# A change to a kernel

A Trainium2 kernel in Tile for eight cores. Each change is traced through the code before it is run; then its result is given, and at the end why.

## The inputs

From the reference program:

~~~python
kernel_name = 'mk_sandwich_d1_jaxref_r8_681cf9'
_drawn_inputs = setup_float32
def setup_float32(seed: int=0):
    np.random.seed(seed)
    _w = jnp.asarray
    def _L0_attn_setup():
        import jax, jax.numpy as jnp
        import numpy as np
        H = 16
        NB = 64
        NH = 6
        key = jax.random.key(0)
        k = jax.random.split(key, 6)
        E = 128
        B, S = (2, 256)
        return {'x': jax.random.normal(k[0], (B, S, E), jnp.float32), 'Wq': jax.random.normal(k[1], (E, E), jnp.float32) * E ** (-0.5), 'bq': jax.random.normal(k[2], (E,), jnp.float32) * 0.02, 'Wv': jax.random.normal(k[3], (E, E), jnp.float32) * E ** (-0.5), 'bv': jax.random.normal(k[4], (E,), jnp.float32) * 0.02, 'hyperplanes': jax.random.normal(k[5], (E // H + 1, NH), jnp.float32)}
    _L0_attn_in = _L0_attn_setup()
    def _L0_ffn_setup():
        import jax, jax.numpy as jnp
        import numpy as np
        D_IN, D_HID = (128, 512)
        def _ternary(key, shape):
            return jax.random.randint(key, shape, -1, 2).astype(jnp.float32)
        def _tlin(x, w, s):
            return jnp.einsum('bsi,oi->bso', x, w) * s
        key = jax.random.key(0)
        ks = jax.random.split(key, 12)
        inv = lambda fan: 1.0 / np.sqrt(fan).astype(np.float32)
        return {'x': jax.random.normal(ks[0], (4, 256, D_IN), dtype=jnp.float32), 'w1_w': _ternary(ks[1], (D_HID, D_IN)), 'w1_s': jax.random.uniform(ks[2], (D_HID,), dtype=jnp.float32) * inv(D_IN), 'w2_w': _ternary(ks[3], (D_HID, D_IN)), 'w2_s': jax.random.uniform(ks[4], (D_HID,), dtype=jnp.float32) * inv(D_IN), 'h1_w': _ternary(ks[5], (D_HID, D_HID)), 'h1_s': jax.random.uniform(ks[6], (D_HID,), dtype=jnp.float32) * inv(D_HID), 'h2_w': _ternary(ks[7], (D_HID, D_HID)), 'h2_s': jax.random.uniform(ks[8], (D_HID,), dtype=jnp.float32) * inv(D_HID), 'w3_w': _ternary(ks[9], (D_IN, D_HID)), 'w3_s': jax.random.uniform(ks[10], (D_IN,), dtype=jnp.float32) * inv(D_HID)}
    _L0_ffn_in = _L0_ffn_setup()
    _d = {'L0_attn_x': _L0_attn_in['x'], 'L0_attn_Wq': _L0_attn_in['Wq'], 'L0_attn_bq': _L0_attn_in['bq'], 'L0_attn_Wv': _L0_attn_in['Wv'], 'L0_attn_bv': _L0_attn_in['bv'], 'L0_attn_hyperplanes': _L0_attn_in['hyperplanes'], 'L0_ffn_w1_w': _L0_ffn_in['w1_w'], 'L0_ffn_w1_s': _L0_ffn_in['w1_s'], 'L0_ffn_w2_w': _L0_ffn_in['w2_w'], 'L0_ffn_w2_s': _L0_ffn_in['w2_s'], 'L0_ffn_h1_w': _L0_ffn_in['h1_w'], 'L0_ffn_h1_s': _L0_ffn_in['h1_s'], 'L0_ffn_h2_w': _L0_ffn_in['h2_w'], 'L0_ffn_h2_s': _L0_ffn_in['h2_s'], 'L0_ffn_w3_w': _L0_ffn_in['w3_w'], 'L0_ffn_w3_s': _L0_ffn_in['w3_s']}
    _x0 = _d['L0_attn_x']
    _d['L0_attn_x'] = jax.random.normal(jax.random.fold_in(jax.random.key(0), 1), (16, 512, 128), dtype=_x0.dtype)
    del _x0
    return _d
def setup_float32(seed=0):
    import zlib
    import numpy as np
    out = dict(_drawn_inputs(seed))
    spreads = {}
    factors = {'L0_attn_bv': 3.199}
    for name, (base, spread) in spreads.items():
        noise = np.random.default_rng([zlib.crc32(name.encode()), seed]).standard_normal(out[name].shape)
        drawn = base * np.exp(spread * noise) if base else spread * noise
        out[name] = jnp.asarray(drawn.astype(out[name].dtype))
    for name, factor in factors.items():
        out[name] = (out[name] * factor).astype(out[name].dtype)
    return out
def setup_inputs():
    return {k: jnp.asarray(v).astype(jnp.bfloat16) for k, v in setup_float32(0).items()}
~~~

## The kernel

This version passes the check below.

~~~python
import math
from concourse import mybir
import concourse.bass as bass
ALU = mybir.AluOpType
AF = mybir.ActivationFunctionType
AX = mybir.AxisListType
BF = mybir.dt.bfloat16
F32 = mybir.dt.float32
NB_ = 2
NT = 4
NH = 16
EPS = 1e-5
BETA = math.sqrt(62.0 / math.sqrt(128.0))
def input_shard_spec():
    return {"L0_attn_x": (("core_a", "core_b", "hbm"), None, None)}
def kernel(tc, ins, outs):
    nc = tc.nc
    x_in = ins["L0_attn_x"]
    out = outs[0]
    from contextlib import ExitStack
    with ExitStack() as st:
        cp = st.enter_context(tc.sbuf_pool(name="const", bufs=1))
        wp = st.enter_context(tc.sbuf_pool(name="work", bufs=2))
        pp = st.enter_context(tc.psum_pool(name="ps", bufs=1))
        dp = st.enter_context(tc.tile_pool(name="dram", bufs=1, space=bass.MemoryType.DRAM))
        def psS(dt=F32):
            return pp.tile([128, 512 if dt == F32 else 1024], dt, name="s", bufs=7)
        def psM(dt=F32):
            return pp.tile([128, 512 if dt == F32 else 1024], dt, name="m", bufs=1)
        nc.scalar.preload_act_table_set("natural_log_exp_and_others")
        x_sb = cp.tile([128, NB_, NT, 128], BF, name="x_sb")
        wqv = cp.tile([128, 2, 128], BF, name="wqv")
        nc.sync.dma_start(out=x_sb[:, 0], in_=x_in[0, :, :].rearrange("(p i) e -> p i e", i=NT))
        nc.scalar.dma_start(out=wqv[:, 0], in_=ins["L0_attn_Wq"][:, :])
        nc.sync.dma_start(out=wqv[:, 1], in_=ins["L0_attn_Wv"][:, :])
        hyp = cp.tile([9, 6], BF, name="hyp")
        bqc = cp.tile([128, 1], BF, name="bqc")
        bvB = cp.tile([128, 128], BF, name="bvB")
        nc.scalar.dma_start(out=hyp[:], in_=ins["L0_attn_hyperplanes"][:, :])
        nc.sync.dma_start(out=bqc[:], in_=ins["L0_attn_bq"][:].unsqueeze(1))
        nc.sync.dma_start(out=x_sb[:, 1], in_=x_in[1, :, :].rearrange("(p i) e -> p i e", i=NT))
        nc.sync.dma_start(out=bvB[:], in_=ins["L0_attn_bv"][:].partition_broadcast(128))
        ident = cp.tile([128, 128], BF, name="ident")
        nc.gpsimd.memset(ident[:], 0.0)
        nc.gpsimd.affine_select(out=ident[:], in_=ident[:], compare_op=ALU.not_equal, fill=1.0, base=0,
                                pattern=[[-1, 128]], channel_multiplier=1)
        id4 = ident[:].rearrange("p (r k) -> p r k", r=4)
        idg = ident[:].rearrange("p (d g r) -> p g r d", g=4, r=4)
        ones = cp.tile([128, 128], BF, name="ones")
        nc.vector.memset(ones[:], 1.0)
        x_w = cp.tile([128, 512], BF, name="x_w")
        nc.vector.memset(x_w[:], 0.0)
        cst = cp.tile([128, 8], F32, name="cst")
        for col, val in ((0, EPS), (1, math.log(BETA)), (2, 0.0), (3, -0.5)):
            nc.vector.memset(cst[:, col:col + 1], val)
        cmat = cp.tile([128, 128], BF, name="cmat")
        nc.vector.tensor_scalar(cmat[:], ident[:], -1.0 / 128.0, None, ALU.add)
        SelL = cp.tile([128, 2, 4, 4, 32], BF, name="SelL")
        SelR = cp.tile([128, 2, 4, 4, 32], BF, name="SelR")
        selm = cp.tile([16, 4, 4, 32], BF, name="selm")
        w6 = cp.tile([128, 6], BF, name="w6")
        Vp = cp.tile([128, NB_ * NT, NH, 32], BF, name="Vp")
        bm = cp.tile([128, 16], BF, name="bm")
        HB = cp.tile([128, 16, 6], BF, name="HB")
        pw = cp.tile([96, 16], BF, name="pw")
        thr = cp.tile([96, 1], F32, name="thr")
        bq = cp.tile([128, 1], F32, name="bq")
        lones = cp.tile([128, 1], F32, name="lones")
        hmask = cp.tile([128, 1], F32, name="hmask")
        selbv = cp.tile([128, 4, 4, 9], BF, name="selbv")
        wh = cp.tile([128, 256], BF, name="wh")
        wl = cp.tile([128, 128], BF, name="wl")
        rep8 = cp.tile([8, 8, 16], BF, name="rep8")
        perm = cp.tile([128, 8, 16], BF, name="perm")
        hrep = cp.tile([9, 16, 6], BF, name="hrep")
        O = cp.tile([128, NB_ * NT, 128], F32, name="O")
        x1 = cp.tile([128, NB_ * NT, 128], F32, name="x1")
        def consts_0():
            nc.vector.tensor_scalar(cmat[:], ident[:], -1.0 / 128.0, None, ALU.add)
            with nc.allow_low_precision(reason="one nonzero term"):
                nc.vector.tensor_reduce(out=bm[:], in_=ident[:].rearrange("p (d h) -> p h d", d=8), axis=AX.X, op=ALU.add)
            nc.vector.tensor_reduce(out=lones[:], in_=id4[:, :, 24:25], axis=AX.XY, op=ALU.add)
            nc.vector.tensor_reduce(out=hmask[:], in_=id4[:, :, 0:8], axis=AX.XY, op=ALU.add)
            nc.vector.tensor_scalar(hmask[:], hmask[:], 1.0 / 62.0, None, ALU.mult)
            nc.vector.tensor_copy(perm[:], ident[:].rearrange("p (h d) -> p d h", d=8))
            nc.vector.tensor_copy(rep8[:], ident[0:8, 0:8].unsqueeze(2).to_broadcast([8, 8, 16]))
            for n in range(6):
                nc.vector.memset(w6[:, n:n + 1], float(2 ** n))
            nc.gpsimd.memset(SelL[:], 0.0)
            pwt = cp.tile([96, 16, 6], BF, name="pwt")
            nc.gpsimd.tensor_tensor(pwt[:], ident[0:96, 0:96].rearrange("p (h n) -> p h n", n=6),
                                    w6[0:96].unsqueeze(1).to_broadcast([96, 16, 6]), ALU.mult)
            for c in (0, 1):
                nc.gpsimd.tensor_copy(SelL[:, 0, :, :, 8 * c:8 * c + 8], idg)
            nc.gpsimd.tensor_copy(SelL[:, 1, :, :, 16:24], idg)
            nc.gpsimd.memset(SelR[:], 0.0)
            for c in (0, 2):
                nc.gpsimd.tensor_copy(SelR[:, 0, :, :, 8 * c:8 * c + 8], idg)
            nc.gpsimd.tensor_copy(SelR[:, 1, :, :, 8:16], idg)
            nc.gpsimd.memset(selm[:], 0.0)
            nc.gpsimd.tensor_copy(selm[:, :, :, 24], ident[0:16, 0:16].rearrange("p (g r) -> p g r", g=4))
            nc.gpsimd.memset(one_row[:], 1.0)
            init_ones(0)
            init_ones(1)
            nc.gpsimd.memset(Vp[:, 0:NT], 0.0)
            nc.gpsimd.memset(Vp[:, 0:NT, :, 8:9], 1.0)
            return pwt
        def warm(n):
            ps = psM()
            for _ in range(n):
                nc.tensor.matmul(ps[:], lhsT=ones[:], rhs=x_w[:], start=True, stop=True)
        def consts_w():
            tp = psS(BF)
            for j in range(2):
                nc.tensor.transpose(tp[:, 128 * j:128 * j + 128], wqv[:, j], ident[:])
            wT = wp.tile([128, 256], BF, name="wT", bufs=1)
            nc.scalar.copy(wT[:, 0:128].rearrange("p (d h) -> p d h", d=8), tp[:, 0:128].rearrange("p (h d) -> p d h", d=8))
            nc.vector.tensor_copy(wT[:, 128:256], tp[:, 128:256])
            yield
            ps = psS()
            nc.tensor.matmul(ps[:, 0:256], lhsT=cmat[:], rhs=wT[:], start=True, stop=True)
            nc.scalar.copy(wh[:], ps[:, 0:256])
            yield
            nc.vector.tensor_tensor(wl[:], ps[:, 0:128], wh[:, 0:128], ALU.subtract)
        def consts_a():
            nc.vector.tensor_copy(hrep[:], hyp[:].unsqueeze(1).to_broadcast([9, 16, 6]))
            ps = psS()
            nc.tensor.matmul(ps[:, 0:6], lhsT=rep8[:].rearrange("p d h -> p (d h)"), rhs=hyp[0:8, :],
                             start=True, stop=True, skip_group_check=True)
            nc.tensor.matmul(ps[0:96, 6:7], lhsT=hrep[:].rearrange("p h n -> p (h n)"), rhs=ident[0:9, 8:9],
                             start=True, stop=True, skip_group_check=True)
            nc.vector.tensor_tensor(HB[:], bm[:].unsqueeze(2).to_broadcast([128, 16, 6]),
                                    ps[:, 0:6].unsqueeze(1).to_broadcast([128, 16, 6]), ALU.mult)
            nc.tensor.matmul(ps[:, 8:9], lhsT=perm[:].rearrange("p d h -> p (d h)"), rhs=bqc[:], start=True, stop=True, skip_group_check=True)
            nc.vector.tensor_scalar(bq[:], ps[:, 8:9], BETA, None, ALU.mult)
            nc.vector.tensor_scalar(thr[:], ps[0:96, 6:7], -BETA, None, ALU.mult)
        def consts_b():
            sb4 = selbv[:, :, :, 0:8]
            nc.gpsimd.tensor_tensor(sb4, bvB[:].rearrange("p (g r d) -> p g r d", g=4, r=4),
                                    id4[:, :, 8:9].unsqueeze(1).to_broadcast([128, 4, 4, 8]), ALU.mult)
            nc.gpsimd.tensor_tensor(sb4, sb4, id4[:, :, 0:8].unsqueeze(1).to_broadcast([128, 4, 4, 8]), ALU.add)
            nc.gpsimd.tensor_copy(selbv[:, :, :, 8], id4[:, :, 8].unsqueeze(1).to_broadcast([128, 4, 4]))
            nc.gpsimd.memset(Vp[:, NT:], 0.0)
            nc.gpsimd.memset(Vp[:, NT:, :, 8:9], 1.0)
        def layernorm_stats(src, nt, name, bias_col, use_pool=False):
            mv = wp.tile([128, nt, 2], F32, name=name + "mv")
            stt = wp.tile([128, nt, 6], F32, name=name + "st")
            for i in range(nt):
                nc.vector.bn_stats(stt[:, i], src(i))
            for i in range(nt):
                nc.vector.bn_aggr(mv[:, i], stt[:, i])
            rs = wp.tile([128, nt], F32, name=name + "rs")
            if use_pool:
                ve = wp.tile([128, nt], F32, name=name + "ve")
                nc.gpsimd.tensor_scalar(ve[:], mv[:, :, 1], EPS, None, ALU.add)
                nc.gpsimd.tensor_tensor(rs[:], ve[:], cst[:, 3:4].to_broadcast([128, nt]), ALU.pow)
            else:
                ln = wp.tile([128, nt], F32, name=name + "ln")
                nc.scalar.activation(ln[:], mv[:, :, 1], AF.Ln, bias=cst[:, 0:1])
                nc.scalar.activation(rs[:], ln[:], AF.Exp, bias=cst[:, bias_col:bias_col + 1], scale=-0.5)
            return mv, rs
        st_b = [dict(L=[None] * 4, R=[None] * 4, H=[None] * 4) for _ in range(NB_)]
        bk_dram = [dp.tile([16, 512], BF, name="bkd%d" % b) for b in range(NB_)]
        Lt = [cp.tile([128, 4, 512], BF, name="Lt%d" % b) for b in range(NB_)]
        Rt = [cp.tile([128, 4, 512], BF, name="Rt%d" % b) for b in range(NB_)]
        Ht = [cp.tile([128, 4, 512], BF, name="Ht%d" % b) for b in range(NB_)]
        one_row = cp.tile([16, 512], BF, name="one_row")
        dL = [dp.tile([32, 16, 512], BF, name="dL%d" % b) for b in range(NB_)]
        dR = [dp.tile([32, 16, 512], BF, name="dR%d" % b) for b in range(NB_)]
        dH = [dp.tile([32, 16, 512], BF, name="dH%d" % b) for b in range(NB_)]
        def evac_L(b, g, ps):
            nc.scalar.activation(Lt[b][:, g], ps[:], AF.Identity, bias=lones[:])
            nc.gpsimd.tensor_scalar(Ht[b][:, g], Lt[b][:, g], hmask[:], None, ALU.mult)
        def st_rows(dst, lo, src):
            nc.sync.dma_start(out=dst[lo:lo + 8].rearrange("d h f -> (d h) f"), in_=src[:])
        def ld_rows(t, n, src, g0):
            for r in range(4):
                nc.sync.dma_start(out=t[32 * r:32 * r + n, g0:4], in_=src[:].rearrange("k (g r) f -> r k g f", r=4)[r, :, g0:4])
        def init_ones(b):
            nc.sync.dma_start(out=dL[b][24], in_=one_row[:])
            for t, lo in ((dL[b], 25), (dR[b], 25), (dH[b], 8)):
                nc.sync.dma_start(out=t[lo:32].rearrange("k h f -> h k f"), in_=x_w[0:16, :].unsqueeze(1).to_broadcast([16, 32 - lo, 512]))
        def mm_R(b, g, ps):
            S = st_b[b]
            nc.tensor.matmul(ps[:], lhsT=SelR[:, 0, g].rearrange("p r k -> p (r k)"), rhs=S["HI"][:], start=True, stop=False)
            nc.tensor.matmul(ps[:], lhsT=SelR[:, 1, g].rearrange("p r k -> p (r k)"), rhs=S["LO"][:], start=False, stop=False)
        def end_R(b, g, ps):
            nc.tensor.matmul(ps[:], lhsT=selm[:, g].rearrange("p r k -> p (r k)"), rhs=st_b[b]["mrow"][:], start=False, stop=True)
            nc.scalar.copy(Rt[b][:, g], ps[:])
        def prep(b):
            S = st_b[b]
            first = b == 0
            tp = psS(BF)
            for i in range(NT):
                nc.tensor.transpose(tp[:, 128 * i:128 * i + 128], x_sb[:, b, i], ident[:])
            xT = wp.tile([128, 512], BF, name="xT")
            nc.scalar.copy(xT[:], tp[:, 0:512])
            mv, rs = layernorm_stats(lambda i: x_sb[:, b, i], NT, "l1", 1)
            yield
            dg = wp.tile([128, 2, NT, 128], BF, name="dg", bufs=1)
            rsh = wp.tile([128, NT], BF, name="rsh")
            rsl = wp.tile([128, NT], F32, name="rsl")
            nc.vector.tensor_copy(rsh[:], rs[:])
            for i in range(NT):
                nc.vector.tensor_scalar(dg[:, 0, i], ident[:], rs[:, i:i + 1], None, ALU.mult)
            nc.vector.tensor_tensor(rsl[:], rs[:], rsh[:], ALU.subtract)
            for i in range(NT):
                nc.vector.tensor_scalar(dg[:, 1, i], ident[:], rsl[:, i:i + 1], None, ALU.mult)
            yield
            pr = psS()
            nc.tensor.matmul(pr[:], lhsT=wh[:, 0:128], rhs=xT[:], start=True, stop=False)
            nc.tensor.matmul(pr[:], lhsT=wl[:], rhs=xT[:], start=False, stop=True)
            rb_ps = psS()
            for k in range(2):
                nc.tensor.matmul(rb_ps[:], lhsT=ones[:], rhs=dg[:, k].rearrange("p t e -> p (t e)"), start=(k == 0), stop=(k == 1))
            prs = wp.tile([128, 512], F32, name="prs", bufs=1)
            nc.scalar.copy(prs[:], pr[:])
            yield
            Pf = wp.tile([128, 512], F32, name="Pf", bufs=1)
            nc.vector.tensor_tensor(Pf[:], prs[:], rb_ps[:], ALU.mult)
            HI = cp.tile([128, 512], BF, name="HI%d" % b)
            LO = cp.tile([128, 512], BF, name="LO%d" % b)
            S["HI"], S["LO"] = HI, LO
            nc.scalar.activation(HI[:], Pf[:], AF.Identity, bias=bq[:])
            yield
            nc.vector.scalar_tensor_tensor(LO[:], Pf[:], bq[:], HI[:], ALU.add, ALU.subtract)
            bp = psS()
            nc.tensor.matmul(bp[0:96, :], lhsT=HB[:].rearrange("p h n -> p (h n)"), rhs=HI[:], start=True, stop=False)
            if first:
                Lps = psS()
                nc.tensor.matmul(Lps[:], lhsT=SelL[:, 0, 0].rearrange("p r k -> p (r k)"), rhs=HI[:], start=True, stop=False)
            nc.tensor.matmul(bp[0:96, :], lhsT=HB[:].rearrange("p h n -> p (h n)"), rhs=LO[:], start=False, stop=True)
            if first:
                nc.tensor.matmul(Lps[:], lhsT=SelL[:, 1, 0].rearrange("p r k -> p (r k)"), rhs=LO[:], start=False, stop=True)
            pm = wp.tile([128, 2], F32, name="pm")
            nc.vector.tensor_reduce(out=pm[:, 0:1], in_=HI[:], axis=AX.X, op=ALU.max)
            g0 = 1 if first else 0
            st_rows(dL[b], 0, HI)
            st_rows(dL[b], 8, HI)
            st_rows(dL[b], 16, LO)
            ld_rows(Lt[b], 32, dL[b], g0)
            hd = wp.tile([128, 512], BF, name="hd", bufs=1)
            nc.gpsimd.tensor_scalar(hd[:], HI[:], 1.0 / 62.0, 1.0, ALU.mult, ALU.mult)
            st_rows(dH[b], 0, hd)
            ld_rows(Ht[b], 32, dH[b], g0)
            if first:
                evac_L(b, 0, Lps)
            sq = wp.tile([128, 512], BF, name="sq", bufs=1)
            nc.gpsimd.tensor_tensor(sq[:], HI[:], HI[:], ALU.mult)
            yield
            bits = wp.tile([96, 512], BF, name="bits")
            nc.vector.tensor_scalar(bits[:], bp[0:96, :], thr[:], None, ALU.is_ge)
            nc.vector.tensor_reduce(out=pm[:, 1:2], in_=HI[:], axis=AX.X, op=ALU.min)
            Bb = cp.tile([128, NH, 512], BF, name="big", bufs=2)
            S["Bb"] = Bb
            def bcast(hs):
                for h in hs:
                    ps = psS()
                    nc.tensor.matmul(ps[:], lhsT=pw[:, h:h + 1].to_broadcast([96, 128]), rhs=bits[:], start=True, stop=True)
                    nc.scalar.copy(Bb[:, h], ps[:])
            if first:
                bcast((0, 1))
            bt_ps = psS()
            for i in range(NT):
                nc.tensor.matmul(bt_ps[:, 16 * i:16 * i + 16], lhsT=bits[:, 128 * i:128 * i + 128], rhs=pw[:], start=(i == 0), stop=(i == 3), skip_group_check=True)
            bt = cp.tile([128, NT, 16], F32, name="bt%d" % b)
            nc.vector.tensor_copy(bt[:], bt_ps[:, 0:64].rearrange("p (t h) -> p t h", h=16))
            S["bt"] = bt
            yield
            c1 = wp.tile([128, 512], BF, name="c1", bufs=1)
            c2 = wp.tile([128, 512], BF, name="c2", bufs=1)
            nc.vector.tensor_scalar(c1[:], HI[:], pm[:, 0:1], None, ALU.mult)
            nc.vector.tensor_scalar(c2[:], HI[:], pm[:, 1:2], None, ALU.mult)
            nc.vector.tensor_tensor(c1[:], c1[:], c2[:], ALU.max)
            bk = psS()
            nc.tensor.matmul(bk[0:16, :], lhsT=pw[:], rhs=bits[:], start=True, stop=True)
            bkr = wp.tile([16, 512], BF, name="bkr")
            nc.scalar.copy(bkr[:], bk[0:16, :])
            nc.sync.dma_start(out=bk_dram[b][:], in_=bkr[:])
            for g in range(1 if first else 0, 4):
                nc.sync.dma_start(out=Bb[:, 4 * g:4 * g + 4], in_=bk_dram[b][4 * g:4 * g + 4, :].partition_broadcast(128))
            if first:
                bcast((2, 3))
            st_rows(dR[b], 0, HI)
            st_rows(dR[b], 8, LO)
            st_rows(dR[b], 16, HI)
            yield
            es = psS()
            ct = psS(BF)
            for i in range(NT):
                nc.tensor.transpose(ct[:, 128 * i:128 * i + 128], c1[:, 128 * i:128 * i + 128], ident[:])
            for i in range(NT):
                nc.tensor.matmul(es[:, 16 * i:16 * i + 16], lhsT=sq[:, 128 * i:128 * i + 128], rhs=bm[:], start=(i == 0), stop=(i == 3), skip_group_check=True)
            em = wp.tile([128, NT * 16], F32, name="em")
            em3 = em[:].rearrange("p (t h) -> p t h", t=4)
            nc.vector.tensor_reduce(out=em3, in_=ct[:, 0:512].rearrange("p (t d h) -> p t h d", t=4, d=8), axis=AX.X, op=ALU.max)
            nc.vector.tensor_tensor(em[:], em[:], es[:, 0:64], ALU.max)
            mn = wp.tile([128, NT, 16], BF, name="mn")
            nc.vector.tensor_scalar(mn[:].rearrange("p t h -> p (t h)"), em[:], -63.0 / 62.0, -5.0, ALU.mult, ALU.add)
            yield
            if first:
                Rps = psS()
                mm_R(b, 0, Rps)
            set_mrow(b, mn)
            if first:
                end_R(b, 0, Rps)
            nc.sync.dma_start(out=dR[b][24], in_=S["mrow"][:])
            ld_rows(Rt[b], 32, dR[b], g0)
            yield
            vps = psS()
            for i in range(NT):
                nc.tensor.matmul(vps[:, 128 * i:128 * i + 128], lhsT=xT[:, 128 * i:128 * i + 128], rhs=wh[:, 128:256], start=(i == 0), stop=(i == 3), skip_group_check=True)
            rsv = wp.tile([128, NT], F32, name="rsv")
            nc.vector.tensor_scalar(rsv[:], rs[:], 1.0 / BETA, None, ALU.mult)
            nc.vector.tensor_tensor(Vp[:, NT * b:NT * b + NT, :, 0:8], rsv[:].unsqueeze(2).unsqueeze(3).to_broadcast([128, NT, 16, 8]),
                                    vps[:].rearrange("p (t h d) -> p t h d", t=4, d=8), ALU.mult)
            yield
        def set_mrow(b, mn):
            mp = psS()
            for i in range(NT):
                nc.tensor.matmul(mp[0:16, 128 * i:128 * i + 128], lhsT=mn[:, i], rhs=ident[:], start=(i == 0), stop=(i == 3), skip_group_check=True)
            mrow = wp.tile([16, 512], BF, name="mrow")
            nc.scalar.copy(mrow[:], mp[0:16, :])
            st_b[b]["mrow"] = mrow
        OFF = (0, 512, 896, 1152)
        SYM = {(g, half): False for g in range(4) for half in range(2)}
        scur = {}
        mcur = {}
        Ecur = {}
        units = [(b, g, half, i) for b in range(NB_) for g in range(4) for i in range(NT) for half in range(2)]
        def do_s(u):
            if u >= len(units):
                return
            b, g, half, i = units[u]
            S = st_b[b]
            L = Lt[b][:, g]
            sym = SYM[g, half]
            c0 = 128 * i if sym else 0
            w = 512 - c0
            if sym and i == 0:
                for j in range(2):
                    mcur[b, g, half, j] = wp.tile([128, 1280], BF, name="M", bufs=6)
            sp = []
            for j in range(2):
                r = 2 * half + j
                rr = slice(32 * r, 32 * r + 32)
                ps = psS()
                nc.tensor.matmul(ps[:, 0:w], lhsT=L[rr, 128 * i:128 * i + 128], rhs=Ht[b][rr, g, c0:512], start=True, stop=True)
                sp.append(ps)
            for j in range(2):
                h = 4 * g + 2 * half + j
                dst = mcur[b, g, half, j][:, OFF[i]:OFF[i] + w] if sym else sp[j][:]
                nc.vector.scalar_tensor_tensor(dst, S["Bb"][:, h, c0:512], S["bt"][:, i, h:h + 1], sp[j][:, 0:w], ALU.is_equal, ALU.mult)
            scur[u] = sp
        def do_a(u):
            b, g, half, i = units[u]
            S = st_b[b]
            L, R = Lt[b][:, g], Rt[b][:, g]
            sym = SYM[g, half]
            A = [psS() for _ in range(2)] if sym else scur[u]
            for j in range(2):
                r = 2 * half + j
                rr = slice(32 * r, 32 * r + 32)
                nc.tensor.matmul(A[j][:], lhsT=L[rr, 128 * i:128 * i + 128], rhs=R[rr, :], start=sym, stop=not sym, skip_group_check=True)
            if sym:
                for j in range(2):
                    M = mcur[b, g, half, j]
                    for k in range(i):
                        o = OFF[k] + 128 * (i - k)
                        nc.tensor.matmul(A[j][:, 128 * k:128 * k + 128], lhsT=M[:, o:o + 128], rhs=ident[:], start=False, stop=False, skip_group_check=True)
                    nc.tensor.matmul(A[j][:, 128 * i:512], lhsT=ident[:], rhs=M[:, OFF[i]:OFF[i] + 512 - 128 * i], start=False, stop=True, skip_group_check=True)
            for j in range(2):
                E = wp.tile([128, 512], BF, name="E", bufs=24)
                nc.scalar.activation(E[:], A[j][:], AF.Exp)
                Ecur[b, g, i, 2 * half + j] = E
        otc = {}
        def av_part(b, g, i):
            if i == 0:
                otc[b, g] = psM()
            OT = otc[b, g]
            for r in range(4):
                nc.tensor.matmul(OT[32 * r:32 * r + 32, :], lhsT=Vp[:, NT * b + i, 4 * g + r, :], rhs=Ecur[b, g, i, r][:],
                                 start=(i == 0), stop=(i == NT - 1), skip_group_check=True)
        def av_end(b, g):
            OTs = wp.tile([128, 512], BF, name="OTs")
            nc.scalar.copy(OTs[:], otc[b, g][:])
            yield
            ot = psM()
            otv = ot[:].rearrange("p (t r k) -> p t r k", t=4, r=4)
            for i in range(NT):
                nc.tensor.matmul(otv[:, i, :, 0:9], lhsT=OTs[:, 128 * i:128 * i + 128], rhs=selbv[:, g], start=(i == 0), stop=(i == 3), skip_group_check=True)
            rec = wp.tile([128, NT, 4], F32, name="rec")
            nc.vector.reciprocal(rec[:], otv[:, :, :, 8])
            nc.vector.tensor_tensor(O[:, NT * b:NT * b + NT, 32 * g:32 * g + 32].rearrange("p t (r d) -> p t r d", d=8),
                                    otv[:, :, :, 0:8], rec[:].unsqueeze(3).to_broadcast([128, NT, 4, 8]), ALU.mult)
            yield
        xn2T = cp.tile([128, NB_, 512], BF, name="xn2T")
        def post_attn(b):
            bg = b == 0
            eng = nc.gpsimd if bg else nc.vector
            sl = slice(NT * b, NT * b + NT)
            def stats(src, name):
                stt = wp.tile([128, NT, 6], F32, name=name + "st")
                mv = wp.tile([128, NT, 2], F32, name=name + "mv")
                for i in range(NT):
                    nc.vector.bn_stats(stt[:, i], src[:, NT * b + i])
                    if i % 2 == 1:
                        yield
                for i in range(NT):
                    nc.vector.bn_aggr(mv[:, i], stt[:, i])
                yield
                ln = wp.tile([128, NT], F32, name=name + "ln")
                rs = wp.tile([128, NT], F32, name=name + "rs")
                nc.scalar.activation(ln[:], mv[:, :, 1], AF.Ln, bias=cst[:, 0:1])
                nc.scalar.activation(rs[:], ln[:], AF.Exp, bias=cst[:, 2:3], scale=-0.5)
                yield
                res[name] = (mv, rs)
            res = {}
            yield from stats(O, "l2")
            mv, rs = res["l2"]
            t = wp.tile([128, NT, 128], F32, name="lt")
            for i in range(NT):
                eng.tensor_scalar(t[:, i], O[:, NT * b + i], mv[:, i, 0:1], rs[:, i:i + 1], ALU.subtract, ALU.mult)
            eng.tensor_tensor(x1[:, sl], t[:], x_sb[:, b], ALU.add)
            for _ in range(4 if bg else 0):
                yield
            yield from stats(x1, "l3")
            mv, rs = res["l3"]
            xn = wp.tile([128, NT, 128], BF, name="xn2")
            for i in range(NT):
                eng.tensor_scalar(xn[:, i], x1[:, NT * b + i], mv[:, i, 0:1], rs[:, i:i + 1], ALU.subtract, ALU.mult)
            for _ in range(4 if bg else 0):
                yield
            tp = psS(BF)
            for i in range(NT):
                nc.tensor.transpose(tp[:, 128 * i:128 * i + 128], xn[:, i], ident[:])
            nc.scalar.copy(xn2T[:, b], tp[:, 0:512])
            yield
        w1T = cp.tile([128, 4, 128], BF, name="w1T")
        w2T = cp.tile([128, 4, 128], BF, name="w2T")
        h1T = cp.tile([128, 4, 512], BF, name="h1T")
        h2T = cp.tile([128, 4, 512], BF, name="h2T")
        w3T = cp.tile([128, 4, 128], BF, name="w3T")
        def prep_weights():
            nc.gpsimd.tensor_scalar(w3n[:], w3n[:], sc[:, 16:17], 1.0, ALU.mult, ALU.mult)
            tp = psS(BF)
            for m in range(4):
                nc.tensor.transpose(tp[:, 128 * m:128 * m + 128], w1n[:, m], ident[:])
                nc.tensor.transpose(tp[:, 512 + 128 * m:640 + 128 * m], w2n[:, m], ident[:])
            nc.scalar.copy(w1T[:].rearrange("p m o -> p (m o)"), tp[:, 0:512])
            nc.scalar.copy(w2T[:].rearrange("p m o -> p (m o)"), tp[:, 512:1024])
            yield
            for (src, dst) in ((h1n, h1T), (h2n, h2T)):
                for k2 in range(2):
                    tp = psS(BF)
                    for kk in range(2):
                        k = 2 * k2 + kk
                        for m in range(4):
                            nc.tensor.transpose(tp[:, 512 * kk + 128 * m:512 * kk + 128 * m + 128], src[:, m, 128 * k:128 * k + 128], ident[:])
                    nc.scalar.copy(dst[:, 2 * k2:2 * k2 + 2].rearrange("p k o -> p (k o)"), tp[:])
                    yield
            tp = psS(BF)
            for k in range(4):
                nc.tensor.transpose(tp[:, 128 * k:128 * k + 128], w3n[:, 128 * k:128 * k + 128], ident[:])
            nc.scalar.copy(w3T[:].rearrange("p k o -> p (k o)"), tp[:, 0:512])
        gT = cp.tile([128, 4, NB_, 512], BF, name="ff", bufs=2)
        h1o = cp.tile([128, 4, NB_, 512], BF, name="ff", bufs=2)
        h2o = cp.tile([128, 4, NB_, 512], BF, name="ff", bufs=2)
        yo = cp.tile([128, NB_ * NT, 128], BF, name="yo")
        def ffn_a(b):
            for m in range(4):
                ps = [psS()[:], psS()[:]]
                nc.tensor.matmul(ps[0], lhsT=w1T[:, m], rhs=xn2T[:, b], start=True, stop=True)
                nc.tensor.matmul(ps[1], lhsT=w2T[:, m], rhs=xn2T[:, b], start=True, stop=True)
                s = wp.tile([128, 512], BF, name="silu", bufs=3)
                nc.scalar.activation(s[:], ps[0], AF.Silu, scale=sc[:, m:m + 1])
                nc.vector.scalar_tensor_tensor(gT[:, m, b], ps[1], sc[:, 4 + m:5 + m], s[:], ALU.mult, ALU.mult)
        def ffn_h(src, wT, dst, sbase, b):
            for m2 in range(2):
                for mm in range(2):
                    ps = psS()
                    m = 2 * m2 + mm
                    for k in range(4):
                        nc.tensor.matmul(ps[:], lhsT=wT[:, k, 128 * m:128 * m + 128], rhs=src[:, k, b], start=(k == 0), stop=(k == 3))
                    nc.scalar.activation(dst[:, m, b], ps[:], AF.Gelu, scale=sc[:, sbase + m:sbase + m + 1])
        def ffn_out(b):
            ps = psS()
            for i in range(NT):
                for k in range(4):
                    nc.tensor.matmul(ps[:, 128 * i:128 * i + 128], lhsT=h2o[:, k, b, 128 * i:128 * i + 128], rhs=w3T[:, k],
                                     start=(i == 0 and k == 0), stop=(i == 3 and k == 3), skip_group_check=True)
            mv, rs = layernorm_stats(lambda i: ps[:, 128 * i:128 * i + 128], NT, "l4", 2, use_pool=True)
            t = wp.tile([128, NT, 128], F32, name="lt4")
            for i in range(NT):
                nc.vector.tensor_scalar(t[:, i], ps[:, 128 * i:128 * i + 128], mv[:, i, 0:1], rs[:, i:i + 1], ALU.subtract, ALU.mult)
            nc.vector.tensor_tensor(yo[:, NT * b:NT * b + NT], t[:], x1[:, NT * b:NT * b + NT], ALU.add)
        def drain(gen):
            for _ in gen:
                pass
        sc_b = cp.tile([128, 17], BF, name="sc_b")
        sc = cp.tile([128, 17], F32, name="sc")
        w1n = cp.tile([128, 4, 128], BF, name="w1n")
        w2n = cp.tile([128, 4, 128], BF, name="w2n")
        h1n = cp.tile([128, 4, 512], BF, name="h1n")
        h2n = cp.tile([128, 4, 512], BF, name="h2n")
        w3n = cp.tile([128, 512], BF, name="w3n")
        def load_weights():
            nc.sync.dma_start(out=w1n[:], in_=ins["L0_ffn_w1_w"][:, :].rearrange("(m p) i -> p m i", p=128))
            nc.sync.dma_start(out=w2n[:], in_=ins["L0_ffn_w2_w"][:, :].rearrange("(m p) i -> p m i", p=128))
            nc.sync.dma_start(out=h1n[:], in_=ins["L0_ffn_h1_w"][:, :].rearrange("(m p) i -> p m i", p=128))
            nc.sync.dma_start(out=h2n[:], in_=ins["L0_ffn_h2_w"][:, :].rearrange("(m p) i -> p m i", p=128))
            nc.sync.dma_start(out=w3n[:], in_=ins["L0_ffn_w3_w"][:, :])
            for k, n in enumerate(("w1_s", "w2_s", "h1_s", "h2_s")):
                nc.sync.dma_start(out=sc_b[:, 4 * k:4 * k + 4], in_=ins["L0_ffn_" + n][:].rearrange("(m p) -> p m", p=128))
            nc.sync.dma_start(out=sc_b[:, 16:17], in_=ins["L0_ffn_w3_s"][:].unsqueeze(1))
            nc.gpsimd.tensor_copy(sc[:], sc_b[:])
        ET = mybir.EngineType
        LA, AVLAG, WARM0, WARM1, WARM2 = 2, 2, 5, 2, 3
        with tc.manual_schedule(engines={ET.PE, ET.DVE, ET.Activation, ET.Pool, ET.SP}):
            pwt = consts_0()
            cw = consts_w()
            p0 = prep(0)
            p1 = prep(1)
            warm(WARM0)
            next(cw)
            next(p0)
            with nc.allow_low_precision(reason="one nonzero term"):
                nc.vector.tensor_reduce(out=pw[:], in_=pwt[:], axis=AX.X, op=ALU.add)
            next(cw)
            drain(cw)
            next(p0)
            consts_a()
            next(p0)
            next(p1)
            next(p0)
            warm(WARM1)
            next(p0)
            next(p1)
            next(p1)
            next(p0)
            next(p1)
            next(p0)
            next(p1)
            consts_b()
            next(p0)
            next(p1)
            warm(WARM2)
            do_s(0)
            next(p0)
            next(p0)
            next(p1)
            do_s(1)
            fifo = []
            def gsteps(fn, *args):
                fn(*args)
                yield
            fifo.insert(0, p1)
            fifo.append(gsteps(load_weights))
            avf, pst = [], []
            def misc():
                while fifo:
                    try:
                        next(fifo[0])
                        return
                    except StopIteration:
                        fifo.pop(0)
            avq = []
            for u in range(len(units)):
                do_s(u + LA)
                do_a(u)
                b, g, half, i = units[u]
                if avq and avq[0][0] <= u:
                    _, ab, ag, ai = avq.pop(0)
                    av_part(ab, ag, ai)
                    if ai == 3:
                        avf.append(av_end(ab, ag))
                        if ag == 3:
                            pst.append(post_attn(ab))
                if avf:
                    if next(avf[0], 1):
                        avf.pop(0)
                elif pst:
                    if next(pst[0], 1):
                        pst.pop(0)
                else:
                    misc()
                if half == 1:
                    avq.append((u + AVLAG, b, g, i))
                if u == 40:
                    fifo.append(prep_weights())
            for _, ab, ag, ai in avq:
                av_part(ab, ag, ai)
            drain(av_end(1, 3))
            for q in avf + pst:
                drain(q)
            drain(post_attn(1))
            while fifo:
                misc()
        for b in range(NB_):
            ffn_a(b)
        for b in range(NB_):
            ffn_h(gT, h1T, h1o, 8, b)
        for b in range(NB_):
            ffn_h(h1o, h2T, h2o, 12, b)
            ffn_out(b)
        every = cp.tile([128, 8, NB_ * NT * 128], BF, name="big", bufs=2)
        with tc.collective(replica_groups=[list(range(8))], shared_outs=[every[:]], sems=1) as cc:
            (recv,) = cc.sems
            inc = cc.remote_dma_broadcast_einops(every[:], yo[:].rearrange("p t e -> p (t e)"), remote_sem=recv, repeat="R p f -> S p R f")
            cc.wait_inc(recv, 16, acquire=[every[:]])
        ov = out[:, :, :].rearrange("(r b) (p i) e -> p r b i e", b=NB_, i=NT)
        ev = every[:].rearrange("p r (b i e) -> p r b i e", b=NB_, i=NT)
        for r in range(8):
            eng = nc.sync if r % 2 == 0 else nc.scalar
            eng.dma_start(out=ov[:, r].rearrange("p b i e -> p b (i e)"), in_=ev[:, r].rearrange("p b i e -> p b (i e)"))
~~~

## The check

Each version is built for the chip and then run in the instruction-level simulator with its race detector on. The run must end, and the outputs must be finite and agree with the reference within bounds. A version can fail by a data race, a semaphore race, a deadlock, NaN or inf, wrong values, a read of memory that it has not written, or a refusal by the build. The simulator fills memory that was never written with NaN and refuses most reads of bytes that still belong to an earlier tile. Tile gives a tile its slot at its first write; tiles of one tag take their slots in the order in which the code first writes them, while other ready work may be reordered; a deadlock over slots is found when the kernel is built.

## Change 1, to the kernel above

~~~diff
--- before.py
+++ after.py
@@ -66,6 +66,7 @@
         thr = cp.tile([96, 1], F32, name="thr")
         bq = cp.tile([128, 1], F32, name="bq")
         lones = cp.tile([128, 1], F32, name="lones")
+        mk8 = cp.tile([8, 4], BF, name="mk8")
         hmask = cp.tile([128, 1], F32, name="hmask")
         selbv = cp.tile([128, 4, 4, 9], BF, name="selbv")
         wh = cp.tile([128, 256], BF, name="wh")
@@ -82,6 +83,7 @@
             nc.vector.tensor_reduce(out=lones[:], in_=id4[:, :, 24:25], axis=AX.XY, op=ALU.add)
             nc.vector.tensor_reduce(out=hmask[:], in_=id4[:, :, 0:8], axis=AX.XY, op=ALU.add)
             nc.vector.tensor_scalar(hmask[:], hmask[:], 1.0 / 62.0, None, ALU.mult)
+            nc.vector.tensor_tensor(mk8[:], ident[0:8, 0:4], ident[0:8, 4:8], ALU.add)
             nc.vector.tensor_copy(perm[:], ident[:].rearrange("p (h d) -> p d h", d=8))
             nc.vector.tensor_copy(rep8[:], ident[0:8, 0:8].unsqueeze(2).to_broadcast([8, 8, 16]))
             for n in range(6):
@@ -197,22 +199,20 @@
             nc.scalar.copy(xT[:], tp[:, 0:512])
             mv, rs = layernorm_stats(lambda i: x_sb[:, b, i], NT, "l1", 1)
             yield
-            dg = wp.tile([128, 2, NT, 128], BF, name="dg", bufs=1)
-            rsh = wp.tile([128, NT], BF, name="rsh")
-            rsl = wp.tile([128, NT], F32, name="rsl")
-            nc.vector.tensor_copy(rsh[:], rs[:])
-            for i in range(NT):
-                nc.vector.tensor_scalar(dg[:, 0, i], ident[:], rs[:, i:i + 1], None, ALU.mult)
-            nc.vector.tensor_tensor(rsl[:], rs[:], rsh[:], ALU.subtract)
-            for i in range(NT):
-                nc.vector.tensor_scalar(dg[:, 1, i], ident[:], rsl[:, i:i + 1], None, ALU.mult)
+            rs8 = wp.tile([128, 8], BF, name="rs8")
+            nc.vector.tensor_copy(rs8[:, 0:4], rs[:])
+            nc.vector.tensor_tensor(rs8[:, 4:8], rs[:], rs8[:, 0:4], ALU.subtract)
+            rt = psS(BF)
+            nc.tensor.transpose(rt[0:8, 0:128], rs8[:], ident[:])
+            zr = wp.tile([8, NT, 128], BF, name="zr")
+            nc.vector.tensor_tensor(zr[:], mk8[:].unsqueeze(2).to_broadcast([8, NT, 128]),
+                                    rt[0:8, 0:128].unsqueeze(1).to_broadcast([8, NT, 128]), ALU.mult)
             yield
             pr = psS()
             nc.tensor.matmul(pr[:], lhsT=wh[:, 0:128], rhs=xT[:], start=True, stop=False)
             nc.tensor.matmul(pr[:], lhsT=wl[:], rhs=xT[:], start=False, stop=True)
             rb_ps = psS()
-            for k in range(2):
-                nc.tensor.matmul(rb_ps[:], lhsT=ones[:], rhs=dg[:, k].rearrange("p t e -> p (t e)"), start=(k == 0), stop=(k == 1))
+            nc.tensor.matmul(rb_ps[:], lhsT=ones[0:8, :], rhs=zr[:].rearrange("p t e -> p (t e)"), start=True, stop=True)
             prs = wp.tile([128, 512], F32, name="prs", bufs=1)
             nc.scalar.copy(prs[:], pr[:])
             yield
@@ -311,9 +311,9 @@
             for i in range(NT):
                 nc.tensor.matmul(vps[:, 128 * i:128 * i + 128], lhsT=xT[:, 128 * i:128 * i + 128], rhs=wh[:, 128:256], start=(i == 0), stop=(i == 3), skip_group_check=True)
             rsv = wp.tile([128, NT], F32, name="rsv")
-            nc.vector.tensor_scalar(rsv[:], rs[:], 1.0 / BETA, None, ALU.mult)
-            nc.vector.tensor_tensor(Vp[:, NT * b:NT * b + NT, :, 0:8], rsv[:].unsqueeze(2).unsqueeze(3).to_broadcast([128, NT, 16, 8]),
-                                    vps[:].rearrange("p (t h d) -> p t h d", t=4, d=8), ALU.mult)
+            nc.gpsimd.tensor_scalar(rsv[:], rs[:], 1.0 / BETA, 1.0, ALU.mult, ALU.mult)
+            for i in range(NT):
+                nc.scalar.activation(Vp[:, NT * b + i, :, 0:8], vps[:, 128 * i:128 * i + 128].rearrange("p (h d) -> p h d", d=8), AF.Copy, scale=rsv[:, i:i + 1])
             yield
         def set_mrow(b, mn):
             mp = psS()
@@ -389,10 +389,16 @@
             otv = ot[:].rearrange("p (t r k) -> p t r k", t=4, r=4)
             for i in range(NT):
                 nc.tensor.matmul(otv[:, i, :, 0:9], lhsT=OTs[:, 128 * i:128 * i + 128], rhs=selbv[:, g], start=(i == 0), stop=(i == 3), skip_group_check=True)
+            Og = O[:, NT * b:NT * b + NT, 32 * g:32 * g + 32].rearrange("p t (r d) -> p t r d", d=8)
             rec = wp.tile([128, NT, 4], F32, name="rec")
-            nc.vector.reciprocal(rec[:], otv[:, :, :, 8])
-            nc.vector.tensor_tensor(O[:, NT * b:NT * b + NT, 32 * g:32 * g + 32].rearrange("p t (r d) -> p t r d", d=8),
-                                    otv[:, :, :, 0:8], rec[:].unsqueeze(3).to_broadcast([128, NT, 4, 8]), ALU.mult)
+            if b == 1 and g == 3:
+                nc.vector.reciprocal(rec[:], otv[:, :, :, 8])
+                nc.vector.tensor_tensor(Og, otv[:, :, :, 0:8], rec[:].unsqueeze(3).to_broadcast([128, NT, 4, 8]), ALU.mult)
+            else:
+                ots = wp.tile([128, NT, 4, 8], F32, name="ots")
+                nc.vector.reciprocal(rec[:], otv[:, :, :, 8])
+                nc.scalar.copy(ots[:], otv[:, :, :, 0:8])
+                nc.gpsimd.tensor_tensor(Og, ots[:], rec[:].unsqueeze(3).to_broadcast([128, NT, 4, 8]), ALU.mult)
             yield
         xn2T = cp.tile([128, NB_, 512], BF, name="xn2T")
         def post_attn(b):
@@ -463,31 +469,33 @@
             for k in range(4):
                 nc.tensor.transpose(tp[:, 128 * k:128 * k + 128], w3n[:, 128 * k:128 * k + 128], ident[:])
             nc.scalar.copy(w3T[:].rearrange("p k o -> p (k o)"), tp[:, 0:512])
-        gT = cp.tile([128, 4, NB_, 512], BF, name="ff", bufs=2)
-        h1o = cp.tile([128, 4, NB_, 512], BF, name="ff", bufs=2)
-        h2o = cp.tile([128, 4, NB_, 512], BF, name="ff", bufs=2)
+        gT, h1o, h2o = [None] * 2, [None] * 2, [None] * 2
+        def ff():
+            return cp.tile([128, 4, 512], BF, name="ff", bufs=4)
         yo = cp.tile([128, NB_ * NT, 128], BF, name="yo")
         def ffn_a(b):
+            gT[b] = ff()
             for m in range(4):
                 ps = [psS()[:], psS()[:]]
                 nc.tensor.matmul(ps[0], lhsT=w1T[:, m], rhs=xn2T[:, b], start=True, stop=True)
                 nc.tensor.matmul(ps[1], lhsT=w2T[:, m], rhs=xn2T[:, b], start=True, stop=True)
                 s = wp.tile([128, 512], BF, name="silu", bufs=3)
                 nc.scalar.activation(s[:], ps[0], AF.Silu, scale=sc[:, m:m + 1])
-                nc.vector.scalar_tensor_tensor(gT[:, m, b], ps[1], sc[:, 4 + m:5 + m], s[:], ALU.mult, ALU.mult)
+                nc.vector.scalar_tensor_tensor(gT[b][:, m], ps[1], sc[:, 4 + m:5 + m], s[:], ALU.mult, ALU.mult)
         def ffn_h(src, wT, dst, sbase, b):
+            dst[b] = ff()
             for m2 in range(2):
                 for mm in range(2):
                     ps = psS()
                     m = 2 * m2 + mm
                     for k in range(4):
-                        nc.tensor.matmul(ps[:], lhsT=wT[:, k, 128 * m:128 * m + 128], rhs=src[:, k, b], start=(k == 0), stop=(k == 3))
-                    nc.scalar.activation(dst[:, m, b], ps[:], AF.Gelu, scale=sc[:, sbase + m:sbase + m + 1])
+                        nc.tensor.matmul(ps[:], lhsT=wT[:, k, 128 * m:128 * m + 128], rhs=src[b][:, k], start=(k == 0), stop=(k == 3))
+                    nc.scalar.activation(dst[b][:, m], ps[:], AF.Gelu, scale=sc[:, sbase + m:sbase + m + 1])
         def ffn_out(b):
             ps = psS()
             for i in range(NT):
                 for k in range(4):
-                    nc.tensor.matmul(ps[:, 128 * i:128 * i + 128], lhsT=h2o[:, k, b, 128 * i:128 * i + 128], rhs=w3T[:, k],
+                    nc.tensor.matmul(ps[:, 128 * i:128 * i + 128], lhsT=h2o[b][:, k, 128 * i:128 * i + 128], rhs=w3T[:, k],
                                      start=(i == 0 and k == 0), stop=(i == 3 and k == 3), skip_group_check=True)
             mv, rs = layernorm_stats(lambda i: ps[:, 128 * i:128 * i + 128], NT, "l4", 2, use_pool=True)
             t = wp.tile([128, NT, 128], F32, name="lt4")
@@ -544,17 +552,18 @@
             consts_b()
             next(p0)
             next(p1)
-            warm(WARM2)
             do_s(0)
             next(p0)
-            next(p0)
             next(p1)
             do_s(1)
+            next(p1)
+            next(p0)
+            next(p1)
+            next(p1)
             fifo = []
             def gsteps(fn, *args):
                 fn(*args)
                 yield
-            fifo.insert(0, p1)
             fifo.append(gsteps(load_weights))
             avf, pst = [], []
             def misc():
@@ -596,20 +605,21 @@
             drain(post_attn(1))
             while fifo:
                 misc()
+        ov = out[:, :, :].rearrange("(r b) (p i) e -> p r b i e", b=NB_, i=NT)
+        def gather(b):
+            every = cp.tile([128, NH, 512], BF, name="big", bufs=2)
+            ev = every[:, 0:8]
+            with tc.collective(replica_groups=[list(range(8))], shared_outs=[ev], sems=1) as cc:
+                (recv,) = cc.sems
+                cc.remote_dma_broadcast_einops(ev, yo[:, NT * b:NT * b + NT].rearrange("p t e -> p (t e)"), remote_sem=recv, repeat="R p f -> S p R f")
+                cc.wait_inc(recv, 16, acquire=[ev])
+            for k in range(4):
+                eng = nc.sync if k % 2 == 0 else nc.scalar
+                eng.dma_start(out=ov[:, 2 * k:2 * k + 2, b].rearrange("p r i e -> p r (i e)"), in_=every[:, 2 * k:2 * k + 2])
         for b in range(NB_):
             ffn_a(b)
         for b in range(NB_):
             ffn_h(gT, h1T, h1o, 8, b)
-        for b in range(NB_):
             ffn_h(h1o, h2T, h2o, 12, b)
             ffn_out(b)
-        every = cp.tile([128, 8, NB_ * NT * 128], BF, name="big", bufs=2)
-        with tc.collective(replica_groups=[list(range(8))], shared_outs=[every[:]], sems=1) as cc:
-            (recv,) = cc.sems
-            inc = cc.remote_dma_broadcast_einops(every[:], yo[:].rearrange("p t e -> p (t e)"), remote_sem=recv, repeat="R p f -> S p R f")
-            cc.wait_inc(recv, 16, acquire=[every[:]])
-        ov = out[:, :, :].rearrange("(r b) (p i) e -> p r b i e", b=NB_, i=NT)
-        ev = every[:].rearrange("p r (b i e) -> p r b i e", b=NB_, i=NT)
-        for r in range(8):
-            eng = nc.sync if r % 2 == 0 else nc.scalar
-            eng.dma_start(out=ov[:, r].rearrange("p b i e -> p b (i e)"), in_=ev[:, r].rearrange("p b i e -> p b (i e)"))
+            gather(b)
~~~

### Trace

1. The hunks in order.
   - `mk8`: a new [8,4] BF constant in `cp`, written in `consts_0`.
   - `prep` step 2: `dg`, `rsh`, `rsl` go. New are `rs8` [128,8], a transpose into an "s" PSUM tile `rt`, and `zr` [8,4,128]. Step 3 has one matmul with K=8.
   - `prep` step 10: `rsv` moves to Pool, and the `Vp` write moves to four ScalarE activations.
   - `av_end`: except at (1,3), PSUM goes to `ots` by ScalarE, and the product is formed on Pool.
   - `ff`: six [128,4,512] tiles over four slots.
   - Schedule: `warm(WARM2)` is removed; p0 step 10 and p1 steps 8 to 10 move.
   - Tail: two gathers, each with an `every` tile of tag "big" and its own semaphore.

2. The row-broadcast algebra. `mk8` is `ident[0:8, 0:4]` plus `ident[0:8, 4:8]`. Row 0 gives column 0, row 3 column 3, row 4 column 0, row 7 column 3, so mk8[k,t] = 1 when k mod 4 = t. `rt[k,e]` is `rs8[e,k]`. The matmul gives the sum over k of mk8[k,t]·rs8[e,k], which is hi[e,t] + lo[e,t] in column (t,e) on all 128 rows. The old `dg` also rounded both parts to bf16, so the precision is equal. The values agree.

3. Legality of those instructions. The transpose has a bf16 input and a bf16 PSUM output, 128 contiguous elements, so every pair fills an aligned word, as the Trainium skill requires for 2-byte transposes. The `zr` product has one PSUM input (`rt`) and one SBUF input (`mk8`); the skill allows VectorE at most one tensor input from PSUM. Only rows 0 to 7 of `rt` are read, all written. `ones[0:8, :]` and `zr` start at partition 0. `mk8` is written in `consts_0` after `ident`, before any `next(p0)`. This closes.

4. Is `Vp` still right? `rsv` is [128,4] F32 in SBUF; Pool reads `rs`, also SBUF. The activation for i takes `vps[:, 128i:128i+128]` as [128,16,8] with `scale=rsv[:, i:i+1]`, and writes `Vp[:, NT*b+i, :, 0:8]`, the same shape. A per-partition scale pointer is an ordinary ACTIVATE operand. Column 8 keeps its 1.0, and the memsets (`consts_0` for b=0, `consts_b` for b=1) precede p0 step 10 and p1 step 10 in code. The output is SBUF, so the narrow-write rule for PSUM does not apply.

5. `av_end`. DVE's reciprocal and ScalarE's copy both read the "m" bank. Could they collide? Tile serialises two engines on one bank, so no. Pool then reads only `ots` and `rec`, both SBUF. `rec` and `ots` have two slots each, and `post_attn` reads `O` through tracked dependencies. The "m" slot: `av_part` with ai=3 at unit u, `av_end` step one in the same trip, step two at u+1, next `av_part` at u+2 because `avq` gains an entry only on half 1. The order of the single slot is therefore OT(g), ot(g), OT(g+1), with no inversion.

6. Counting the `prep` steps under the new order. Before `do_s(0)`, p0 has had 8 and p1 6. Then come p0 step 9, p1 step 7, `do_s(1)`, p1 step 8, p0 step 10, p1 step 9, p1 step 10. `do_s(0)` needs `Lt`, `Ht` group 0 (step 5), `Bb` heads 0 and 1, and `bt` (step 6). `do_s(1)` needs heads 2 and 3, from `bcast((2, 3))` in step 7. `do_a(0)` needs `Rt` group 0 from `end_R` in step 9. All precede. The generator's end after its tenth yield emits nothing, so dropping p1 from `fifo` loses nothing.

7. PSUM "s" slots, seven. Could the moved steps exhaust them? After `do_s(1)` four are held by units 0 and 1. p1 step 8 adds `es` and `ct`: six, both released by `em` reads. p0 step 10 adds `vps`: five. p1 step 9 adds `mp`: five. p1 step 10: five. The loop then starts with `do_s(2)`: six. A strictly rotating assignment would have `es` land on unit 0's slot: s0 takes 0 and 1, Rps 2, mp 3, bk 4, s1 5 and 6, es 0 again. The old order would meet this too (s0, Rps, mp, vps, bk, then s1's second tile is the eighth), and it builds, so slots come from the free ones. Tile's description says the same: slots from a free pool. No deadlock here.

8. Single-slot work tags. p1's `sq` is written in p1 step 5 while p0 reads `sq` in p0 step 8, later in code. Pool waits at that write; PE's p0 step 8 needs only p0's `sq`, `c1` and `bm`, so Pool is released. `c1` of p1 (step 7) follows the transposes of p0 step 8. Pool's new `rsv` follows `consts_b` and waits on nothing later. ScalarE's `Vp` activations wait on that `rsv` and on `vps`; neither waits for a later ScalarE instruction. No cycle.

9. SP order: `dR[1][24]` and the `Rt[1]` loads are now ahead of `load_weights`. They wait on `mrow` of p1, produced from earlier code. `mrow` has two slots for two blocks. This closes.

10. `ff` slots by first write: gT0, gT1, h1o0, h2o0 take four; h1o1 is the fifth and takes gT0's slot, whose last reader is the first `ffn_h` of b=0; h2o1 takes a slot free by then, gT1's last readers being the `ffn_h` that writes h1o1, which precedes h2o1. Each `ffn_h` indexes `src[b][:, k]` and `ffn_out` indexes `h2o[b]`, set beforehand. The bytes are 4 × 4 KiB, equal to 2 × 8 KiB. Other growth (`ots` 1 KiB, `zr` for `dg`) is small.

11. The gathers. `every` is [128,16,512] BF, 16 KiB, equal to `Bb`. The third and fourth tiles of "big" follow the two `Bb`, whose last reads are in the main loop. Only `every[:, 0:8]` is received, and k = 0..3 reads rows 0:2, 2:4, 4:6, 6:8, so the unwritten half is never read. `ov[:, 2k:2k+2, b]` is [128,2,4,128] with i and e contiguous, merged to 512, matching the source. Core r's block b lands on batch 2r+b, as before.

12. Does `ffn_out(1)` overwrite what gather 0 sends? It writes `yo[:, 4:8]`; gather 0 reads `yo[:, 0:4]`. They are disjoint. The wait value 16 with eight senders is that of the passing gather; the skill ties engine participation to the slowest dimension, 128 partitions here, not to the halved free size.

13. Could a fast core's second gather satisfy the first wait? Each `tc.collective(..., sems=1)` asks for its own semaphore, and the two receive tiles differ. Whether the builder could reuse a semaphore, and how its ready handshake is ordered, is not printed; nothing shown makes the two waits share one. Peers run the same program in the same order, so no crossed wait appears.

14. Weighing. No wrong index, unwritten read, illegal operand or slot cycle was found. The riskiest new access is the second gather's remote write beside the first; separate `every` tiles and a separate `recv` from each `with tc.collective` close it as far as the code shows. The forecast is that the version passes, with leftover doubt on collective internals.

Verdict before the run: it passes the check (chance of passing: 77 in 100).

### Result

The version passed the check.

## Why change 1 passed

A near version deadlocked:

~~~text
concourse.bass_interp.DeadlockException: Deadlock detected!
Tile ff_178 (needed by I-1793, InstActivation from kernel.py::493) is waiting for a slot of tag 'ff' (without tag= or offset=, a tile's tag is its name) of pool 'const' (bufs=2); all of that tag's slots are held by ff_176, ff_177.
If the tiles on a line above must be live at the same time, raise bufs= for their tag or give some of them another tag.
Core 0, ins I-1813, InstMatmult from kernel.py::498 deadlocked waiting for instruction I-1793, InstActivation from kernel.py::493 to complete in instruction I-1813
[cut]
~~~

From that version to this one (the hunks that bear on the fault; one other is left out):

~~~diff
--- before.py
+++ after.py
@@ -472,9 +470,10 @@
                 nc.tensor.transpose(tp[:, 128 * k:128 * k + 128], w3n[:, 128 * k:128 * k + 128], ident[:])
             nc.scalar.copy(w3T[:].rearrange("p k o -> p (k o)"), tp[:, 0:512])
-        gT = cp.tile([128, 4, NB_, 512], BF, name="ff", bufs=2)
-        h1o = cp.tile([128, 4, NB_, 512], BF, name="ff", bufs=2)
-        h2o = cp.tile([128, 4, NB_, 512], BF, name="ff", bufs=2)
+        gT, h1o, h2o = [None] * 2, [None] * 2, [None] * 2
+        def ff():
+            return cp.tile([128, 4, 512], BF, name="ff", bufs=4)
         yo = cp.tile([128, NB_ * NT, 128], BF, name="yo")
         def ffn_a(b):
+            gT[b] = ff()
             for m in range(4):
                 ps = [psS()[:], psS()[:]]
@@ -483,6 +482,7 @@
                 s = wp.tile([128, 512], BF, name="silu", bufs=3)
                 nc.scalar.activation(s[:], ps[0], AF.Silu, scale=sc[:, m:m + 1])
-                nc.vector.scalar_tensor_tensor(gT[:, m, b], ps[1], sc[:, 4 + m:5 + m], s[:], ALU.mult, ALU.mult)
+                nc.vector.scalar_tensor_tensor(gT[b][:, m], ps[1], sc[:, 4 + m:5 + m], s[:], ALU.mult, ALU.mult)
         def ffn_h(src, wT, dst, sbase, b):
+            dst[b] = ff()
             for m2 in range(2):
                 for mm in range(2):
@@ -490,11 +490,11 @@
                     m = 2 * m2 + mm
                     for k in range(4):
-                        nc.tensor.matmul(ps[:], lhsT=wT[:, k, 128 * m:128 * m + 128], rhs=src[:, k, b], start=(k == 0), stop=(k == 3))
-                    nc.scalar.activation(dst[:, m, b], ps[:], AF.Gelu, scale=sc[:, sbase + m:sbase + m + 1])
+                        nc.tensor.matmul(ps[:], lhsT=wT[:, k, 128 * m:128 * m + 128], rhs=src[b][:, k], start=(k == 0), stop=(k == 3))
+                    nc.scalar.activation(dst[b][:, m], ps[:], AF.Gelu, scale=sc[:, sbase + m:sbase + m + 1])
         def ffn_out(b):
             ps = psS()
             for i in range(NT):
                 for k in range(4):
-                    nc.tensor.matmul(ps[:, 128 * i:128 * i + 128], lhsT=h2o[:, k, b, 128 * i:128 * i + 128], rhs=w3T[:, k],
+                    nc.tensor.matmul(ps[:, 128 * i:128 * i + 128], lhsT=h2o[b][:, k, 128 * i:128 * i + 128], rhs=w3T[:, k],
                                      start=(i == 0 and k == 0), stop=(i == 3 and k == 3), skip_group_check=True)
             mv, rs = layernorm_stats(lambda i: ps[:, 128 * i:128 * i + 128], NT, "l4", 2, use_pool=True)
~~~

It could most easily have broken at the `ff` slots. The tail now runs `ffn_h(gT, h1T, h1o, 8, b)`, `ffn_h(h1o, h2T, h2o, 12, b)` and `ffn_out(b)` for one block before the other.

The near version has that fused loop, but with whole tiles: `gT`, `h1o` and `h2o`, each [128, 4, NB_, 512], on `bufs=2`. Its message says `ff_178` is needed by activation I-1793 while `ff_176` and `ff_177` hold both slots. By the order of first writes these are `h2o`, `gT` and `h1o`. `gT` frees only after block 1's first `ffn_h`, whose matmuls stand in the code behind block 0's `ffn_out`. The message shows matmul I-1813 waiting for I-1793; counted from the hunk header `-490,11`, line 493 is the Gelu activation of `ffn_h` and line 498 the matmul of `ffn_out`.

The cure is `return cp.tile([128, 4, 512], BF, name="ff", bufs=4)`, called per block. First writes run gT0, gT1, h1o0, h2o0, h1o1, h2o1. The fifth takes gT0's slot, whose readers precede it; the sixth finds a slot whose readers also precede it.

The rule behind the message is that a tile needs a slot whose holder's last access does not wait, through data or through an order that Tile keeps, such as that of the first writes of one tag, for that tile's writes. The original kernel kept two whole-tile slots safe with separate loops: both blocks read `gT` before `h2o` was written.

The trace in hindsight. The forecast was right. Step 10 decided it, with the right first-write order and last readers.

Step 7 is false in "es 0 again": the transposes into `ct` stand before the matmuls into `es`, so by first write a rotation would give `ct` slot 0 and `es` slot 1, both unit 0's; its conclusion is not touched. Step 8 is false in "needs only p0's `sq`, `c1` and `bm`": the transposes into `ct` also read `ident`. Step 9 is true but wrongly suggests a change in "are now ahead of `load_weights`": `fifo.insert(0, p1)` already put them ahead.

Step 12 rested the count on engine participation; in fact each of eight pushing senders adds 2, giving 16. Step 13 guessed at semaphore allocation. Step 14 ranked the gathers riskiest, though the near fault was in `ff`.

The pass settles the PSUM slot doubt of step 7 and, for the simulator, the gather doubt of step 13; the chip was not run.

To carry over. When per-block loops are fused over tiles that share one tag, list the first writes in order and check that each reused slot's last reader comes before the new tile's first write. A tile spanning both blocks stays held until the last block's reader.
